# Reordering of the per-head attention loop: output projection, score and attend stages, and the first shared-expert halves at the tail

A Trainium2 kernel in Tile, reviewed for correctness before it was run.

## The reference

~~~python
import numpy as np
import jax
import jax.numpy as jnp
def _softmax(x, axis=-1):
    return jax.nn.softmax(x, axis=axis)
def _gelu(x):
    return jax.nn.gelu(x, approximate=True)
def _silu(x):
    return jax.nn.silu(x)
def _sigmoid(x):
    return jax.nn.sigmoid(x)
def _layernorm(x, axis=-1, eps=1e-05):
    m = jnp.mean(x, axis=axis, keepdims=True)
    v = jnp.var(x, axis=axis, keepdims=True)
    return (x - m) / jnp.sqrt(v + eps)
def _scatter_add(tgt, idx, src, axis=0):
    return tgt.at[idx].add(src)
def _segment_sum(src, seg, n):
    return jax.ops.segment_sum(src, seg, n)
kernel_name = 'mk_xattn_ffn_d1_seqx_r4_092552'
def setup_inputs(seed: int=0):
    np.random.seed(seed)
    _w = jnp.asarray
    def _rec_inputs():
        import jax
        import jax.numpy as jnp
        _rk = jax.random.key(seed)
        x = 7.22e-05 + 1 * jax.random.normal(jax.random.fold_in(_rk, 1), (4, 512, 512), jnp.float32)
        _lenS = 512 - jax.random.randint(jax.random.fold_in(_rk, 7), (4,), 0, max(1, 512 // 4) + 1, jnp.int32)
        _lenS2 = 512 - jax.random.randint(jax.random.fold_in(_rk, 8), (4,), 0, max(1, 512 // 4) + 1, jnp.int32)
        _ctx_1024P = jax.random.normal(jax.random.fold_in(_rk, 11), (4, 16, 256), jnp.float32)
        _ctx_1024c = jax.random.dirichlet(jax.random.fold_in(_rk, 511), 0.3 * jnp.ones((16,), jnp.float32), (4, 512))
        _ctx_1024t = jnp.einsum('bsk,bkd->bsd', _ctx_1024c, _ctx_1024P)
        _ctx_1024t = _ctx_1024t * jax.lax.rsqrt(jnp.mean(jnp.square(_ctx_1024t)) + 1e-12) * 0.953939
        ctx_1024 = 2.81802e-05 + 1.00001 * (_ctx_1024t + 0.3 * jax.random.normal(jax.random.fold_in(_rk, 611), (4, 512, 256), jnp.float32))
        return (x, ctx_1024)
    x, ctx_1024 = _rec_inputs()
    def _L0_xattn_setup():
        import jax, jax.numpy as jnp
        import numpy as np
        key = jax.random.key(seed)
        ks = jax.random.split(key, 6)
        B, L, N, C, D = (8, 128, 512, 256, 128)
        return {'teacher_logits': jax.random.normal(ks[0], (B, L, N), dtype=jnp.float32), 'teacher_features': jax.random.normal(ks[1], (B, N, C), dtype=jnp.float32), 'Wq': jax.random.normal(ks[2], (D, C), dtype=jnp.float32) * (1.0 / np.sqrt(C)), 'bq': jnp.zeros((D,), dtype=jnp.float32), 'Wk': jax.random.normal(ks[3], (D, C), dtype=jnp.float32) * (1.0 / np.sqrt(C)), 'bk': jnp.zeros((D,), dtype=jnp.float32)}
    _L0_xattn_all = _L0_xattn_setup()
    _L0_xattn_in = {k: v for k, v in _L0_xattn_all.items() if k in ('Wq', 'bq', 'Wk', 'bk')}
    del _L0_xattn_all
    def _L0_ffn_setup():
        import jax, jax.numpy as jnp
        import numpy as np
        B, S, D = (2, 512, 512)
        H, HD = (16, 128)
        E, K, I = (16, 6, 352)
        SI = 704
        EPS = 1e-06
        def rmsnorm(x, w):
            v = jnp.mean(jnp.square(x), axis=-1, keepdims=True)
            return x * jax.lax.rsqrt(v + EPS) * w
        key = jax.random.key(seed)
        ks = jax.random.split(key, 14)
        s = 0.02
        return {'hidden_states': jax.random.normal(ks[0], (B, S, D), jnp.float32), 'ln1_w': jnp.ones((D,), jnp.float32), 'ln2_w': jnp.ones((D,), jnp.float32), 'wq': jax.random.normal(ks[1], (D, H * HD), jnp.float32) * s, 'wk': jax.random.normal(ks[2], (D, H * HD), jnp.float32) * s, 'wv': jax.random.normal(ks[3], (D, H * HD), jnp.float32) * s, 'wo': jax.random.normal(ks[4], (H * HD, D), jnp.float32) * s, 'gate_w': jax.random.normal(ks[5], (E, D), jnp.float32) * s, 'eg_w': jax.random.normal(ks[6], (E, I, D), jnp.float32) * s, 'eu_w': jax.random.normal(ks[7], (E, I, D), jnp.float32) * s, 'ed_w': jax.random.normal(ks[8], (E, D, I), jnp.float32) * s, 'sg_w': jax.random.normal(ks[9], (SI, D), jnp.float32) * s, 'su_w': jax.random.normal(ks[10], (SI, D), jnp.float32) * s, 'sd_w': jax.random.normal(ks[11], (D, SI), jnp.float32) * s}
    _L0_ffn_all = _L0_ffn_setup()
    _L0_ffn_in = {k: v for k, v in _L0_ffn_all.items() if k in ('ln1_w', 'ln2_w', 'wq', 'wk', 'wv', 'wo', 'gate_w', 'eg_w', 'eu_w', 'ed_w', 'sg_w', 'su_w', 'sd_w')}
    del _L0_ffn_all
    return {'x': x, 'ctx_1024': ctx_1024, 'L0_xattn_Wq': _L0_xattn_in['Wq'], 'L0_xattn_bq': _L0_xattn_in['bq'], 'L0_xattn_Wk': _L0_xattn_in['Wk'], 'L0_xattn_bk': _L0_xattn_in['bk'], 'L0_ffn_ln1_w': _L0_ffn_in['ln1_w'], 'L0_ffn_ln2_w': _L0_ffn_in['ln2_w'], 'L0_ffn_wq': _L0_ffn_in['wq'], 'L0_ffn_wk': _L0_ffn_in['wk'], 'L0_ffn_wv': _L0_ffn_in['wv'], 'L0_ffn_wo': _L0_ffn_in['wo'], 'L0_ffn_gate_w': _L0_ffn_in['gate_w'], 'L0_ffn_eg_w': _L0_ffn_in['eg_w'], 'L0_ffn_eu_w': _L0_ffn_in['eu_w'], 'L0_ffn_ed_w': _L0_ffn_in['ed_w'], 'L0_ffn_sg_w': _L0_ffn_in['sg_w'], 'L0_ffn_su_w': _L0_ffn_in['su_w'], 'L0_ffn_sd_w': _L0_ffn_in['sd_w']}
def reference(x, ctx_1024, L0_xattn_Wq, L0_xattn_bq, L0_xattn_Wk, L0_xattn_bk, L0_ffn_ln1_w, L0_ffn_ln2_w, L0_ffn_wq, L0_ffn_wk, L0_ffn_wv, L0_ffn_wo, L0_ffn_gate_w, L0_ffn_eg_w, L0_ffn_eu_w, L0_ffn_ed_w, L0_ffn_sg_w, L0_ffn_su_w, L0_ffn_sd_w):
    import jax
    import jax.numpy as jnp
    def _L0_xattn_ref(teacher_logits, teacher_features, Wq, bq, Wk, bk):
        import jax, jax.numpy as jnp
        import numpy as np
        query = jnp.einsum('bnc,dc->bnd', teacher_features, Wq) + bq
        key = jnp.einsum('bnc,dc->bnd', teacher_features, Wk) + bk
        energy = jnp.einsum('bnd,bmd->bnm', query, key)
        attention = jax.nn.softmax(energy, axis=-1)
        x_m = jnp.einsum('bln,bmn->blm', teacher_logits, attention)
        return x_m
    def _L0_ffn_ref(hidden_states, ln1_w, ln2_w, wq, wk, wv, wo, gate_w, eg_w, eu_w, ed_w, sg_w, su_w, sd_w):
        import jax, jax.numpy as jnp
        import numpy as np
        B, S, D = (2, 512, 512)
        H, HD = (16, 128)
        E, K, I = (16, 6, 352)
        SI = 704
        EPS = 1e-06
        def rmsnorm(x, w):
            v = jnp.mean(jnp.square(x), axis=-1, keepdims=True)
            return x * jax.lax.rsqrt(v + EPS) * w
        b, s, d = hidden_states.shape
        x = hidden_states
        h = rmsnorm(x, ln1_w)
        q = (h @ wq).reshape(b, s, H, HD)
        k = (h @ wk).reshape(b, s, H, HD)
        v = (h @ wv).reshape(b, s, H, HD)
        scores = jnp.einsum('bqhd,bkhd->bhqk', q, k) / np.sqrt(HD).astype(np.float32)
        causal = jnp.tril(jnp.ones((s, s), bool))
        scores = jnp.where(causal, scores, jnp.float32(-1000000000.0))
        attn = jax.nn.softmax(scores, axis=-1)
        ao = jnp.einsum('bhqk,bkhd->bqhd', attn, v).reshape(b, s, H * HD) @ wo
        x = x + ao
        h = rmsnorm(x, ln2_w)
        t = h.reshape(-1, d)
        T = t.shape[0]
        logits = t @ gate_w.T
        probs = jax.nn.softmax(logits, axis=-1)
        topv, topi = jax.lax.top_k(probs, K)
        topv = topv / jnp.sum(topv, axis=-1, keepdims=True)
        cw = jnp.zeros((T, E), t.dtype).at[jnp.arange(T)[:, None], topi].add(topv)
        g = jnp.einsum('td,eid->eti', t, eg_w)
        u = jnp.einsum('td,eid->eti', t, eu_w)
        hh = jax.nn.silu(g) * u
        routed = jnp.einsum('eti,edi,te->td', hh, ed_w, cw)
        shared = jax.nn.silu(t @ sg_w.T) * (t @ su_w.T) @ sd_w.T
        out = x + (routed + shared).reshape(b, s, d)
        return out
    x = x + _L0_xattn_ref(_layernorm(x, axis=-1), ctx_1024, L0_xattn_Wq, L0_xattn_bq, L0_xattn_Wk, L0_xattn_bk)
    x = x + _L0_ffn_ref(_layernorm(x, axis=-1), L0_ffn_ln1_w, L0_ffn_ln2_w, L0_ffn_wq, L0_ffn_wk, L0_ffn_wv, L0_ffn_wo, L0_ffn_gate_w, L0_ffn_eg_w, L0_ffn_eu_w, L0_ffn_ed_w, L0_ffn_sg_w, L0_ffn_su_w, L0_ffn_sd_w)
    return x
_drawn_inputs = setup_inputs
def setup_inputs(seed=0):
    import zlib
    import numpy as np
    out = dict(_drawn_inputs(seed))
    spreads = {'L0_xattn_bq': (0.0, 0.1),
     'L0_xattn_bk': (0.0, 2.0),
     'L0_ffn_ln1_w': (1.0, 0.6),
     'L0_ffn_ln2_w': (1.0, 0.6)}
    factors = {'L0_ffn_wq': 8.0,
     'L0_ffn_wk': 8.0,
     'L0_ffn_gate_w': 8.0,
     'L0_ffn_eg_w': 6.943,
     'L0_ffn_eu_w': 6.789,
     'L0_ffn_ed_w': 6.789,
     'L0_ffn_sg_w': 8.0,
     'L0_ffn_su_w': 8.0,
     'L0_ffn_sd_w': 8.0}
    for name, (base, spread) in spreads.items():
        noise = np.random.default_rng([zlib.crc32(name.encode()), seed]).standard_normal(out[name].shape)
        drawn = base * np.exp(spread * noise) if base else spread * noise
        out[name] = jnp.asarray(drawn.astype(out[name].dtype))
    for name, factor in factors.items():
        out[name] = (out[name] * factor).astype(out[name].dtype)
    return out
~~~

## The kernel before

This version passed the check below.

Parts that the change does not touch are left out, as marked.

~~~python
import math
from contextlib import ExitStack
import concourse.bass as bass
import concourse.tile as tile
from concourse import mybir
from concourse.masks import make_identity
from concourse._compat import with_exitstack
F16 = mybir.dt.float16
F32 = mybir.dt.float32
I32 = mybir.dt.int32
U32 = mybir.dt.uint32
AF = mybir.ActivationFunctionType
ALU = mybir.AluOpType
AX = mybir.AxisListType
P = 128
B, S, D = 4, 512, 512
T = B * S
C = D // P
NT = S // P
CC = 256 // P
H, HD = 16, 128
G = 8
HG = H // G
GW = HG * HD
E, K, I = 16, 6, 352
SI = 704
G2 = 2 * I
IP = 3 * P
SR = SI - 5 * P
LB = T // P
CAP = 832
FB = CAP // P
HB = CAP - FB * P
CUTS = (0, FB // 2 * P, CAP)
CW = CAP - CUTS[1]
ON = 60
ROWS = E * T + 1
WS = 256.0
HS = 16.0
VS = 64.0
PS = 4096.0
GS = 8.0
LAG = 1
MLAG = 2
PSC = 1.0 / (HS * WS)
@with_exitstack
def xattn_moe_block_kernel(ctx: ExitStack, tc: tile.TileContext, x, ctxT, wqkx, bqk, ln1, ln2,
                           wqk, wv, wo, gate, ew0, ew1, ed, sgu, sd, out, stop=None):
    nc = tc.nc
    const = ctx.enter_context(tc.tile_pool(name="const", bufs=1))
    hpool = ctx.enter_context(tc.tile_pool(name="hpool", bufs=4))
    dram = ctx.enter_context(tc.tile_pool(name="dram", bufs=1, space=bass.MemoryType.DRAM))
    psum = ctx.enter_context(tc.tile_pool(name="psum", bufs=1, space=bass.MemoryType.PSUM))
    NB = dict(a=3, s=3, w=2)
    def bank(tag, name):
        return psum.tile([P, 512], F32, tag=tag, name=name, bufs=NB[tag])
# ... lines 57 to 63 left out
    def mm3(o, terms, start=True, stop=True, hold=None):
        n = len(terms)
        for j, (lh, ll, rh, rl) in enumerate(terms):
            ins = nc.tensor.matmul(o, lh, rh, start=start and j == 0, stop=False)
            if hold and j == 0:
                after(ins, hold)
            nc.tensor.matmul(o, lh, rl, start=False, stop=False)
            ins = nc.tensor.matmul(o, ll, rh, start=False, stop=stop and j == n - 1)
        return ins
    def flip(o, i):
        return nc.sync.dma_start_transpose(out=o, in_=i)
    def after(ins, first):
        tc.add_manual_dep(ins.ins, first.ins.name,
                          mybir.DependencyInfo(mybir.DependencyClass.NoSync, mybir.DependencyReason.DATA),
                          reason="order on the queue")
    mhalf = const.tile([P, NT], F32, name="mhalf")
# ... lines 80 to 84 left out
    ident = const.tile([P, P], F32, name="ident")
    make_identity(nc, ident)
    tri = const.tile([P, P], F32, name="tri")
# ... lines 88 to 90 left out
    causal = const.tile([P, S], F32, name="causal")
    nc.vector.memset(causal, 0.0)
    nc.vector.tensor_scalar(causal[:, S - P:], tri, -1e9, None, ALU.mult)
    su = const.tile([P, P], F16, name="su")
    nc.vector.tensor_copy(su, tri)
    onesm = const.tile([P, P], F16, name="onesm")
    nc.vector.memset(onesm, 1.0)
    ioi = const.tile([P, E], I32, name="ioi")
    nc.gpsimd.iota(ioi, pattern=[[1, E]], base=0, channel_multiplier=0)
    ioe = const.tile([P, E], F32, name="ioe")
    nc.vector.tensor_copy(ioe, ioi)
    kp1 = const.tile([P, K], F32, name="kp1")
    nc.vector.tensor_scalar(kp1, ioe[:, :K], 1.0, None, ALU.add)
    ebase = const.tile([P, E], F32, name="ebase")
    nc.vector.tensor_scalar(ebase, ioe, float(T), 1.0, ALU.mult, ALU.add)
    iopi = const.tile([P, 1], I32, name="iopi")
    nc.gpsimd.iota(iopi, pattern=[[0, 1]], base=0, channel_multiplier=1)
    iop = const.tile([P, 1], F32, name="iop")
    nc.vector.tensor_copy(iop, iopi)
    hid_d = [dram.tile([P, NT, D], F32, name=f"hid_d{b}") for b in range(B)]
    x1_d = [dram.tile([P, NT, D], F32, name=f"x1_d{b}") for b in range(B)]
    wqk_d = [dram.tile([P, 2048], F16, name=f"wqk_d{h}") for h in range(H)]
    wv_d = [dram.tile([P, 8 * GW], F16, name=f"wv_d{g}") for g in range(G)]
    wo_d = [dram.tile([P, 2 * HG * D], F16, name=f"wo_d{g}") for g in range(G)]
    xs_d = dram.tile([ROWS, 2 * D], F16, name="xs_d")
    r_d = [dram.tile([P, NT, D], F32, name=f"r_d{b}") for b in range(B)]
    y_d = dram.tile([E * CAP + 1, D], F32, name="y_d")
    yo_d = dram.tile([ROWS, D], F32, name="yo_d")
    cw = const.tile([P, B * NT, K], F32, name="cw")
    tid = const.tile([P, B * NT, K], F32, name="tid")
    slot = const.tile([P, B * NT, K], F32, name="slot")
    slotu = const.tile([P, B * NT, K], U32, name="slotu")
    macc = const.tile([P, E], F16, name="macc0")
# ... lines 124 to 129 left out
    rp = rctx.enter_context(tc.tile_pool(name="rp", bufs=1, reuse_waits="tile"))
    h2ps = {}
    bctx = ctx.enter_context(ExitStack())
    def bpool(name, bufs=2):
        return bctx.enter_context(tc.tile_pool(name=name, bufs=bufs, reuse_waits="tile"))
    actx = ctx.enter_context(ExitStack())
    ap_ = actx.enter_context(tc.tile_pool(name="ap", bufs=1, side="right", reuse_waits="tile"))
    at_ = actx.enter_context(tc.tile_pool(name="at", bufs=2, side="right", reuse_waits="tile"))
    asm = actx.enter_context(tc.tile_pool(name="asm", bufs=4, side="right", reuse_waits="tile"))
# ... lines 139 to 148 left out
    def ctx_load(b):
        t = stg.tile([P, 1024], F32, tag="st", name="ct32").rearrange("p (c s) -> p c s", c=CC)
        nc.sync.dma_start(t, ctxT[b])
        return t
    ct0 = ctx_load(0)
    wx32 = at_.tile([P, 2 * CC * P], F32, tag="f", name="wx32")
    nc.sync.dma_start(wx32, wqkx.rearrange("p a c d -> p (a c d)"))
    wxp = ap_.tile([P, 2, 2 * CC * P], F16, name="wxp")
    split(wxp[:, 0], wxp[:, 1], wx32, WS)
    bx = ap_.tile([P, 2], F32, name="bx")
    nc.sync.dma_start(bx, bqk)
    ln1b = ap_.tile([P, D], F32, name="ln1b")
    early_st = {}
    def xattn(b):
        ct32 = ctx_load(b) if b else ct0
        xt = (ap_ if b else x2p).tile([P, NT, D], F32, tag="xt" if b else "x2", name=f"xt{b}")
        nc.sync.dma_start(xt, x[b].rearrange("(t p) d -> p t d", p=P))
        if b == 0:
            nc.sync.dma_start(ln1b, ln1.partition_broadcast(P))
            for nm, src in (("wqk0", wqk[0]), ("wv0", wv[0])):
                t = vp.tile([P, NT, 2, GW], F16, tag="vt", name=f"{nm}_st")
                early_st[nm] = t.rearrange("p t a d -> p (t a d)").bitcast(F32)
                nc.sync.dma_start(early_st[nm], src)
        ctp = ap_.tile([P, 2, CC, S], F16, name="ctp")
        for j, ins in enumerate(split(ctp[:, 0], ctp[:, 1], ct32, HS)):
# ... lines 174 to 179 left out
        def tmp(nm, dt):
            n = 1024 if dt is F16 else S
            if b:
                return at_.tile([P, n], dt, tag="h" if dt is F16 else "f", name=nm)
            i = used[nm] = used.get(nm, -1) + 1
            if nm in ("lx", "hd"):
                if i % 2 == 0:
                    used[nm, 0] = wg.tile([P, 1024], F32, tag="wo", name=nm)
                return used[nm, 0][:, i % 2 * S:(i % 2 + 1) * S]
            pool, tag = spare[nm][i % len(spare[nm])]
            return pool.tile([P, n], dt, tag=tag, name=nm, bufs={"h2": 1, "x1t": 1, "h2p": 4}.get(tag))
        def pair(t):
            return t, t[:, :S], t[:, S:]
        lnp, ptp = ((ap_ if b else ht).tile([P, 2 * C, S], F16, tag=nm if b else "pt", name=f"{nm}{b}")
                    for nm in ("lnp", "ptp"))
        rs = asm.tile([P, NT], F32, name="rs4", bufs=2)
        nb = asm.tile([P, NT], F32, name="nb4", bufs=2)
        def stats():
            mv = asm.tile([P, NT, 2], F32, name="mvs", bufs=2)
            for m in range(NT):
                st = asm.tile([P, 6], F32, name="st")
                ins = nc.vector.bn_stats(st, xt[:, m, :])
                if b == 1 and m == 0:
                    after(ins, zz["hh", 0])
                nc.vector.bn_aggr(mv[:, m, :], st)
# ... lines 205 to 219 left out
        for a in range(2):
            ps = bank("a", f"xq{b}_{a}")
            w0 = [a * CC * P + c * P for c in range(CC)]
            mm3(ps, [(wxp[:, 0, w0[c]:w0[c] + P], wxp[:, 1, w0[c]:w0[c] + P],
                      ctp[:, 0, c, :], ctp[:, 1, c, :]) for c in range(CC)],
                hold=zz["xm", 0, 3] if b == 1 and a >= 1 else None)
            t = ap_.tile([P, 2, S], F16, name=f"xqk{a}", bufs=2)
            qf = tmp("qf", F32)
# ... lines 228 to 230 left out
            split1(t[:, 0], t[:, 1], qf)
            qk.append(t)
        if b == 0:
            after(nc.vector.tensor_scalar(ln1b, ln1b, HS, None, ALU.mult), zz["rs", 0])
        yield
        for m in range(NT):
# ... lines 237 to 244 left out
            nm = asm.tile([P, 1], F32, name="nm")
# ... lines 246 to 249 left out
            sm = asm.tile([P, 1], F32, name="sm")
            nc.scalar.activation(pm, ps, AF.Exp, bias=nm, accum_out=sm)
            rc = asm.tile([P, 1], F32, name="rc")
# ... lines 253 to 258 left out
        hT[b] = hpool.tile([P, 2 * C, S], F16, tag="hT", name=f"hT{b}")
        for t in range(NT):
# ... lines 261 to 264 left out
            nc.vector.scalar_tensor_tensor(xv, ps, 1.0 / (WS * PS), xv, ALU.mult, ALU.add)
            q = nc.gpsimd if b else nc.sync
            q.dma_start(x1_d[b][:, t, :], xv)
            st = asm.tile([P, 6], F32, name="st")
            nc.vector.bn_stats(st, xv)
            mv = asm.tile([P, 2], F32, name="mv")
            nc.vector.bn_aggr(mv, st)
            r2 = asm.tile([P, 2], F32, name="r2")
# ... lines 273 to 278 left out
            nb = asm.tile([P, 1], F32, name="nb")
# ... lines 280 to 283 left out
            if stop == "A":
                nc.sync.dma_start(out[b, tl], hd)
            yield
            hh, hi, lo = pair(tmp("hh", F16))
# ... lines 288 to 300 left out
    ln2b = const.tile([P, D], F32, name="ln2b")
    nc.sync.dma_start(ln2b, ln2.partition_broadcast(P))
    after(nc.vector.tensor_scalar(ln2b, ln2b, HS, None, ALU.mult), zz["sm", 0][1])
    zrow = xp.tile([1, D], F32, tag="x1t", name="zrow", bufs=1)
# ... lines 305 to 307 left out
    g32 = const.tile([P, C * E], F32, name="g32")
    nc.sync.dma_start(g32, gate)
    gtp = const.tile([P, 2, C, E], F16, name="gtp")
    gtf = gtp.rearrange("p a c e -> p a (c e)")
# ... lines 312 to 315 left out
    def shared_pool():
        actx.close()
        sp = ctx.enter_context(tc.tile_pool(name="sp", bufs=1, side="right", reuse_waits="tile"))
        shx["p"] = ctx.enter_context(tc.tile_pool(name="ac0", bufs=1, side="right", reuse_waits="tile"))
        shw = shx["w"] = sp.tile([P, 2, C * 2 * SI], F16, name="shw")
        sdw = shx["d"] = sp.tile([P, 2, 6 * D], F16, name="sdw")
        for j in range(0, C * 2 * SI, 1024):
            pieces.append((shw[:, :, j:min(j + 1024, C * 2 * SI)], sgu[:, j:min(j + 1024, C * 2 * SI)]))
        for j in range(0, 6 * D, 1024):
            pieces.append((sdw[:, :, j:j + 1024], sd[:, j:j + 1024]))
    def fetch(b, pool, tag, n, src, scr, nm):
        w = pool.tile([P, 2, n], F16, tag=tag, name=f"{nm}_{b}")
# ... lines 328 to 333 left out
        else:
            st_ = stg.tile([P, 1024], F32, tag="st", name=f"{nm}_st")
            ins = nc.sync.dma_start(st_[:, :n], src)
            if nm == "wqk1":
                after(ins, zz["hT", 0])
        for j, ins in enumerate(split(w[:, 0], w[:, 1], st_[:, :n], WS)):
            if first:
                after(ins, zz["sm", 0][j])
        ins = (nc.sync if nm == "wqk0" else nc.gpsimd).dma_start(scr, w.rearrange("p a n -> p (a n)"))
        if nm != "wqk0":
            zz["pad"] = ins
# ... lines 345 to 349 left out
    def shared_weights():
        if loaded:
            dst, st_ = loaded.pop()
            for ins in split(dst[:, 0], dst[:, 1], st_, WS):
                pin(ins)
            if not pieces:
                nc.vector.tensor_copy(dst[SR:, 0, D:], dst[:SR, 1, D:])
        if pieces:
            dst, src = pieces.pop(0)
            n = src.shape[1]
            st_ = stg.tile([P, 1024], F32, tag="st", name="shst")[:, :n]
            pin(nc.gpsimd.dma_start(st_, src))
            loaded.append((dst, st_))
    def scatter(n):
        while scat and n:
            tt, k = scat.pop(0)
            ins = nc.gpsimd.indirect_dma_start(
                out=xs_d, out_offset=bass.IndirectOffsetOnAxis(ap=slotu[:, tt, k:k + 1], axis=0),
                in_=h2ps[tt], in_offset=None)
            tc.declare_no_dep(ins.ins, group="scat", reason="the slots differ")
            tc.add_to_no_dep_group("scat", ins.ins)
            scats.append(ins)
            n -= 1
    scats = []
# ... lines 374 to 378 left out
    def route1(b, x2):
        ms = bsm.tile([P, NT], F32, name="rms")
        for t in range(NT):
            sq = xp.tile([P, D], F16, tag="h2", name="rsq", bufs=1)
            nc.scalar.activation(sq, x2[:, t, :], AF.Square, scale=1.0 / math.sqrt(D),
                                 accum_out=ms[:, t:t + 1])
        rr = bsm.tile([P, NT], F32, name="rrs")
        rsqrt(rr, ms, 1e-6)
        h2T[b] = hpool.tile([P, 2 * C, S], F16, tag="hT", name=f"h2T{b}")
        for t in range(NT):
            tt = b * NT + t
            tl = slice(t * P, (t + 1) * P)
            h2 = xp.tile([P, D], F32, tag="h2", name="h2", bufs=1)
            nc.vector.scalar_tensor_tensor(h2, x2[:, t, :], rr[:, t:t + 1], ln2b, ALU.mult, ALU.mult)
            h2p = h2ps[tt] = rp.tile([P, 2 * D], F16, tag="h2p", name="h2p", bufs=4)
            split1(h2p[:, :D], h2p[:, D:], h2, nc.vector if b == B - 1 else nc.gpsimd)
            zz["flip"] = flip(h2T[b][:, :, tl], h2p)
            x1t = xp.tile([P, D], F32, tag="x1t", name="x1t", bufs=1)
# ... lines 397 to 399 left out
    def route2(b):
# ... lines 401 to 412 left out
        mx = rp.tile([P, NT], F32, name="gmx", bufs=1)
        nc.vector.tensor_reduce(mx, lgv, AX.X, ALU.max)
        pr = rp.tile([P, NT, E], F32, name="gpr", bufs=1)
        nc.vector.tensor_tensor(pr, lgv, mx.unsqueeze(2).to_broadcast([P, NT, E]), ALU.subtract)
        nc.scalar.activation(pr, pr, AF.Exp, scale=PSC)
        sm = rp.tile([P, NT], F32, name="gsm", bufs=1)
        nc.vector.tensor_reduce(sm, pr, AX.X, ALU.add)
        rc = rp.tile([P, NT], F32, name="grc", bufs=1)
        nc.vector.reciprocal(rc, sm)
        nc.vector.tensor_tensor(pr, pr, rc.unsqueeze(2).to_broadcast([P, NT, E]), ALU.mult)
        v8 = rp.tile([P, NT, 8], F32, name="v8", bufs=1)
        i8 = rp.tile([P, NT, 8], U32, name="i8", bufs=1)
# ... lines 425 to 427 left out
        sv = rp.tile([P, NT], F32, name="gsv", bufs=1)
        nc.vector.tensor_reduce(sv, v8[:, :, :K], AX.X, ALU.add)
        rv = rp.tile([P, NT], F32, name="grv", bufs=1)
        nc.vector.reciprocal(rv, sv)
        ix = rp.tile([P, NT, K], F32, name="ix", bufs=1)
        nc.vector.tensor_copy(ix, i8[:, :, :K])
        oh = rp.tile([P, NT * K, E], F32, name="oh", bufs=1)
# ... lines 435 to 437 left out
        mf = rp.tile([P, NT, E], F32, name="mf", bufs=1)
        nc.vector.tensor_reduce(mf, oh.rearrange("p (t k) e -> p t e k", k=K), AX.X, ALU.add)
        mm = rp.tile([P, NT, E], F16, name="mm", bufs=1)
        nc.vector.tensor_copy(mm, mf)
        cs = mf
        for sft in (1, 2, 4, 8):
            nx = rp.tile([P, NT, E], F32, name="rcs", bufs=2)
# ... lines 445 to 450 left out
    def route3(b):
# ... lines 452 to 455 left out
        for t in range(NT):
# ... lines 457 to 459 left out
            m2 = const.tile([P, E], F16, name=f"macc{b}_{t}")
            nc.gpsimd.tensor_tensor(m2, macc, mm[:, t, :], ALU.add)
            macc = m2
        rb = rp.tile([P, NT, E], F32, name="rb", bufs=1)
# ... lines 464 to 466 left out
        w4 = rp.tile([P, NT * K, E], F32, name="w4", bufs=1)
# ... lines 468 to 478 left out
        for t in range(NT):
            for k in range(K):
                scat.append((b * NT + t, k))
    x2s, vts, aos, qks, pts = {}, {}, {}, {}, {}
    def values(b, g):
        hb = hT[b]
        wvt = fetch(b, wg, "wv", C * GW, wv[g], wv_d[g], f"wv{g}").rearrange("p a (c d) -> p a c d", c=C)
        vt = vts[b, g] = vp.tile([P, NT, 2, GW], F16, tag="vt", name="vt")
        for t2 in range(0, NT, 2):
            if t2:
                yield
            ps = bank("a", f"v{b}_{g}_{t2}").rearrange("p (t d) -> p t d", t=2)
            for t in range(t2, t2 + 2):
                tl = slice(t * P, (t + 1) * P)
                mm3(ps[:, t - t2], [(hb[:, c, tl], hb[:, C + c, tl], wvt[:, 0, c], wvt[:, 1, c])
                                    for c in range(C)])
            split(vt[:, t2:t2 + 2, 0], vt[:, t2:t2 + 2, 1], ps, VS * PSC)
    def queries(b, h):
        hb = hT[b]
        wt = fetch(b, wp, "wqk", 1024, wqk[h], wqk_d[h], f"wqk{h}").rearrange("p l (a c d) -> p l a c d", a=2, c=C)
        qk = qks[b, h] = []
        pss = [bank("a", f"qk{b}_{h}_{a}") for a in range(2)]
        w = S // 2 if b == h == 0 else S
        for j in range(0, S, w):
            if j:
                yield
            for a in range(2):
                mm3(pss[a][:, j:j + w], [(wt[:, 0, a, c], wt[:, 1, a, c], hb[:, c, j:j + w], hb[:, C + c, j:j + w])
                                         for c in range(C)])
        for a, ps in enumerate(pss):
            t = hq.tile([P, 2, S], F16, tag=f"qk{a}", name=f"qkt{a}")
            split(t[:, 0], t[:, 1], ps, PSC * (4.0 / math.sqrt(HD) if a == 0 else 0.25))
            qk.append(t)
    def scores(b, h):
        qk = qks[b, h]
        pt = pts[b, h] = ht.tile([P, 2 * NT, S], F16, tag="pt", name="pt")
        for t in range(NT):
            w = (t + 1) * P
            tl = slice(t * P, w)
            if t == 2:
                ps = low
            else:
                ps = bank("s", f"sc{b}_{h}_{t}")
            if t == 0:
                low, ps = ps[:, P:], ps[:, :P]
            nc.tensor.matmul(ps[:, :w], qk[0][:, 0, tl], qk[1][:, 0, :w], start=True, stop=False)
            nc.tensor.matmul(ps[:, :w], qk[0][:, 0, tl], qk[1][:, 1, :w], start=False, stop=False)
            nc.tensor.matmul(ps[:, :w], qk[0][:, 1, tl], qk[1][:, 0, :w], start=False, stop=True)
            nm = bsm.tile([P, 1], F32, name="bnm")
            pe = he.tile([P, w], F32, tag=f"pe{t}", name=f"pe{t}")
            nc.vector.tensor_tensor_reduce(pe, ps[:, :w], causal[:, S - w:], -1.0, 3e38, ALU.add, ALU.min, nm)
            sm = bsm.tile([P, 1], F32, name="bsum")
            nc.scalar.activation(pe, pe, AF.Exp, bias=nm, scale=-1.0, accum_out=sm)
            rc = bsm.tile([P, 1], F32, name="brc")
            nc.vector.reciprocal(rc, sm)
            nc.vector.tensor_scalar(rc, rc, PS, None, ALU.mult)
            pn = he.tile([P, 2 * w], F16, tag=f"pn{t}", name=f"pn{t}")
            pv = pn.rearrange("p (k a q) -> p k a q", a=2, q=P)
            split(pv[:, :, 0], pv[:, :, 1], pe.rearrange("p (k q) -> p k q", q=P), rc)
            flip(pt[:, :2 * (t + 1), tl], pn)
    def attend(b, h):
        g, hh = divmod(h, HG)
        vt, pt = vts[b, g], pts[b, h]
        if hh == 0:
            aos[b, g] = vp.tile([P, HG, 2, S], F16, name="ao")
        ao = aos[b, g]
        pv = bank("w", f"av{b}_{h}")
        hl = slice(hh * HD, (hh + 1) * HD)
        for k in range(NT):
            mm3(pv[:, k * P:], [(vt[:, k, 0, hl], vt[:, k, 1, hl], pt[:, 2 * k, k * P:],
                                 pt[:, 2 * k + 1, k * P:])], start=k == 0, stop=k == NT - 1)
        split(ao[:, hh, 0], ao[:, hh, 1], pv, 1.0 / PS)
    def project(b, g):
        if g == 0:
            x2s[b] = x2p.tile([P, NT, D], F32, tag="x2", name="x2")
            nc.gpsimd.dma_start(x2s[b], hid_d[b])
        ao, x2 = aos[b, g], x2s[b]
        wot = fetch(b, wg, "wo", HG * D, wo[g], wo_d[g], f"wo{g}").rearrange("p a (c d) -> p a c d", c=HG)
        for t in range(NT):
            tl = slice(t * P, (t + 1) * P)
            ps = bank("w", f"wo{b}_{g}_{t}")
            mm3(ps, [(ao[:, j, 0, tl], ao[:, j, 1, tl], wot[:, 0, j], wot[:, 1, j]) for j in range(HG)])
            nc.vector.scalar_tensor_tensor(x2[:, t, :], ps, 1.0 / (VS * WS), x2[:, t, :], ALU.mult, ALU.add)
    accs = {}
    def residual(b):
        if b not in accs:
            pool = hpool if b else shx["p"]
            accs[b] = pool.tile([P, NT, D], F32, tag="hT", name=f"acc{b}")
            nc.sync.dma_start(accs[b], r_d[b])
        return accs[b]
    SH = S // 2
    def gate_up(b, half, hid, tmp):
        shw = shx["w"]
        cl = slice(half * SH, (half + 1) * SH)
        hs = hid().rearrange("p (i a s) -> p i a s", i=6, a=2)
        for ic in range(6):
            R = P if ic < 5 else SR
            def proj(ps, a):
                o0 = ic * 8 * P + a * C * P
                mm3(ps, [(shw[:, 0, o0 + c * P:o0 + (c + 1) * P], shw[:, 1, o0 + c * P:o0 + (c + 1) * P],
                          h2T[b][:, c, cl], h2T[b][:, C + c, cl]) for c in range(C)])
            t = tmp()
            sg, hf = t[:, :SH], t[:, SH:]
            pg = bank("a", f"sg{b}_{half}_{ic}")[:, :SH]
            proj(pg, 0)
            nc.scalar.activation(sg[:R], pg[:R], AF.Silu, scale=PSC)
            if ic < 5:
                pu = bank("w", f"su{b}_{half}_{ic}")[:, :SH]
                proj(pu, 1)
                nc.vector.scalar_tensor_tensor(hf[:R], pu, GS * PSC, sg[:R], ALU.mult, ALU.mult)
            else:
                nc.vector.tensor_scalar(hf[:R], pg[R:2 * R], GS * PSC, None, ALU.mult)
                nc.vector.tensor_tensor(hf[:R], hf[:R], sg[:R], ALU.mult)
            split1(hs[:R, ic, 0], hs[:R, ic, 1], hf[:R])
            if ic == 5:
                nc.scalar.activation(hs[R:2 * R, ic, 0], hf[:R], AF.Copy)
        return hs
    def store(tt, acc):
        nc.sync.dma_start(out[tt // NT, (tt % NT) * P:(tt % NT + 1) * P, :], acc)
    def shared_down(b, half, hs, last=False):
        sdw = shx["d"]
        acc = residual(b)
        for t in range(half * NT // 2, (half + 1) * NT // 2):
            tl = slice(t * P - half * SH, (t + 1) * P - half * SH)
            ps = bank("s", f"sy{b}_{t}")
            mm3(ps, [(hs[:, ic, 0, tl], hs[:, ic, 1, tl],
                      sdw[:, 0, ic * D:(ic + 1) * D], sdw[:, 1, ic * D:(ic + 1) * D]) for ic in range(5)], stop=False)
            nc.tensor.matmul(ps, hs[:, 5, 0, tl], sdw[:, 0, 5 * D:], start=False, stop=False)
            nc.tensor.matmul(ps, hs[:SR, 5, 1, tl], sdw[:SR, 0, 5 * D:], start=False, stop=True)
            nc.vector.scalar_tensor_tensor(acc[:, t], ps, 1.0 / (GS * WS), acc[:, t], ALU.mult, ALU.add)
            if last:
                store(b * NT + t, acc[:, t])
    def early():
        return (lambda: ht.tile([P, 2 * NT, S], F16, tag="pt", name="hs0").rearrange("p k s -> p (k s)")[:, :12 * SH],
                lambda: stg.tile([P, 1024], F32, tag="st", name="sg0")[:, :2 * SH])
    NH = B * H
    for n in range(NH + LAG):
        if n < NH:
            b, h = divmod(n, H)
            if h == 0:
                for j in range(1, b + 1):
                    step(j, 99)
                if b == B - 1:
                    shared_pool()
            parts = [queries(b, h)]
            if h % HG == 0:
                parts.append(values(b, h // HG))
            if n == 0:
                parts.reverse()
                for p in parts:
                    next(p)
            for p in parts:
                for _ in p:
                    pass
        m = n - LAG
        if n == NH:
            hs0 = [gate_up(0, 0, *early())]
        if 0 <= m < NH:
            attend(*divmod(m, H))
        if n < NH:
            scores(*divmod(n, H))
        if 0 <= m < NH:
            b, h = divmod(m, H)
            if h % HG == HG - 1 and h // HG != 0:
                if h // HG == 1:
                    project(b, 0)
                project(b, h // HG)
            if n == NH:
                hs0.append(gate_up(0, 1, *early()))
            if h == H - 1:
                route1(b, x2s[b])
                if stop == "B":
                    nc.sync.dma_start(out[b].rearrange("(t p) d -> p t d", p=P), x2s[b])
        if m >= H:
            b, h = divmod(m - H, H)
            if h == 3:
                route2(b)
            elif h == 4:
                route3(b)
            scatter(2)
            shared_weights()
        if H // 2 <= n < H // 2 + E:
            pad_rows(n - H // 2)
        if n < NH:
            b, h = divmod(n, H)
            step(min(b + 1, B - 1), 2 if h < 10 else 1)
    if stop == "B":
        return
    for half in range(2):
        shared_down(0, half, hs0[half])
    bctx.close()
    st2 = ctx.enter_context(tc.tile_pool(name="st2", bufs=2, side="right", reuse_waits="tile"))
    def shared_up(b, half):
        return gate_up(b, half, lambda: st2.tile([P, 12 * SH], F16, name="hs"),
                       lambda: st2.tile([P, 2 * SH], F32, name="sgt"))
    def shared(b, half):
        shared_down(b, half, shared_up(b, half))
    route2(B - 1)
    route3(B - 1)
    scatter(B * NT * K)
    for half in range(2):
        shared(1, half)
    rctx.close()
    xin = ctx.enter_context(tc.tile_pool(name="xin", bufs=3, reuse_waits="tile"))
    mw = ctx.enter_context(tc.tile_pool(name="mw", bufs=2, reuse_waits="tile"))
    mp = ctx.enter_context(tc.tile_pool(name="mp", bufs=2, reuse_waits="tile"))
    ms1 = ctx.enter_context(tc.tile_pool(name="ms1", bufs=1, reuse_waits="tile"))
    GA = G2 - HB
    NA = C * GA
    def part(dsts, src, n, first=False):
        st_ = mw.tile([P, IP * 4], F32, tag="est", name="est", bufs=3)
        src(st_[:, :n])
        o = 0
        for hi, lo in dsts:
            w = math.prod(hi.shape[1:])
            v = st_[:, o:o + w]
            if len(hi.shape) == 3:
                v = v.rearrange("p (a b) -> p a b", a=hi.shape[1])
            for ins in split(hi, lo, v, WS):
                if first:
                    pin(ins)
            o += w
    def weights(load, first=False):
        wt = mw.tile([P, 2, NA], F16, name="wt")
        wb = mw.tile([P, C, 2, HB], F16, name="wb")
        dt = mw.tile([P, 2, 3 * D], F16, name="dt")
        for j in range(2):
            cl, ca = slice(j * 2, j * 2 + 2), slice(j * 2 * GA, (j + 1) * 2 * GA)
            part([(wt[:, 0, ca], wt[:, 1, ca]), (wb[:, cl, 0], wb[:, cl, 1])],
                 lambda o, j=j: load(o, (ew0, ew1)[j]), 2 * G2, first)
        part([(dt[:, 0], dt[:, 1])], lambda o: load(o, ed), 3 * D, first)
        return wt, wb, dt
    def static_weights(e):
        def load(dst, src):
            nc.sync.dma_start(dst, src[e * P:(e + 1) * P, :])
        return weights(load, e == 0)
    cps = bank("s", "cnt")
    nc.tensor.matmul(cps[:, :E], onesm, macc, start=True, stop=True)
    cnt = ms1.tile([P, E], F32, name="cnt")
    nc.vector.tensor_copy(cnt, cps[:, :E])
    NL = LB - FB
    thr = ms1.tile([P, NL], F32, name="thr")
    nc.vector.tensor_scalar(thr, ioe[:, FB:], float(P), float(CAP), ALU.mult, ALU.max)
    gt = ms1.tile([P, E, NL], F32, name="gt")
    nc.vector.tensor_tensor(gt, cnt.unsqueeze(2).to_broadcast([P, E, NL]),
                            thr.unsqueeze(1).to_broadcast([P, E, NL]), ALU.is_gt)
    mt = ms1.tile([P, E], F32, name="mt")
    nc.vector.tensor_reduce(mt, gt, AX.X, ALU.add)
    cs = mt
    for sft in (1, 2, 4, 8):
        nx = ms1.tile([P, E], F32, name=f"cs{sft}")
        nc.vector.tensor_copy(nx[:, :sft], cs[:, :sft])
        nc.vector.tensor_tensor(nx[:, sft:], cs[:, sft:], cs[:, :E - sft], ALU.add)
        cs = nx
    tot = ms1.tile([1, 1], I32, name="tot")
    nc.vector.tensor_copy(tot, cs[0:1, E - 1:E])
    fl = ms1.tile([P, E], F32, name="fl")
    nc.vector.tensor_scalar(fl, cs, iop, None, ALU.is_le)
    ex = ms1.tile([P, 1], F32, name="ex")
    nc.vector.tensor_reduce(ex, fl, AX.X, ALU.add)
    nc.vector.tensor_tensor(fl, fl, mt, ALU.mult)
    eb = ms1.tile([P, 1], F32, name="eb")
    nc.vector.tensor_reduce(eb, fl, AX.X, ALU.add)
    ri = ms1.tile([P, 1], F32, name="ri")
    nc.vector.scalar_tensor_tensor(ri, ex, float(LB), iop, ALU.mult, ALU.add)
    nc.vector.tensor_tensor(ri, ri, eb, ALU.subtract)
    nc.vector.tensor_scalar(ri, ri, float(FB), float(E * LB - 1), ALU.add, ALU.min)
    nc.vector.tensor_scalar(ex, ex, float(E - 1), None, ALU.min)
    def spread(v, base, nm):
        dg = ms1.tile([P, P], F16, tag="dg", name=nm + "d")
        nc.vector.tensor_scalar(dg, ident, v, None, ALU.mult)
        wps = bank("s", nm + "p")
        nc.tensor.matmul(wps[:, :P], onesm, dg, start=True, stop=True)
        wf = ms1.tile([P, P], F32, tag="wf", name=nm + "f")
        nc.vector.tensor_scalar(wf, wps[:, :P], float(P), iop, ALU.mult, ALU.add)
        w = ms1.tile([P, P], U32, name=nm)
        nc.vector.tensor_scalar(w, wf, base, None, ALU.add)
        return w
    wix = spread(ex, 0.0, "wix")
    xix = spread(ri, 1.0, "xix")
    xts = {}
    def rows_in(e, h):
        lo, hi = CUTS[h], CUTS[h + 1]
        t = xts[e, h] = xin.tile([P, 2 * C, hi - lo], F16, tag="xT", name="xT")
        flip(t, xs_d[1 + e * T + lo:1 + e * T + hi, :])
    nxt = static_weights(0)
    rows_in(0, 0)
    rows_in(0, 1)
    for half in range(2):
        shared(2, half)
    sf, tf = (v.rearrange("p t k -> p (t k)") for v in (slot, tid))
    rk, lt = (ms1.tile([P, B * NT * K], F32, name=nm) for nm in ("rkk", "rlt"))
    yru = ms1.tile([P, B * NT, K], U32, name="yru")
    yrc = ms1.tile([P, B * NT, K], U32, name="yrc")
    nc.vector.scalar_tensor_tensor(rk, tf, -float(T), sf, ALU.mult, ALU.add)
    nc.vector.tensor_scalar(lt, rk, float(CAP + 1), None, ALU.is_lt)
    nc.vector.scalar_tensor_tensor(rk, tf, float(CAP), rk, ALU.mult, ALU.add)
    nc.vector.tensor_tensor(rk, rk, lt, ALU.mult)
    nc.vector.tensor_copy(yrc.rearrange("p t k -> p (t k)"), rk)
    nc.vector.tensor_tensor(lt, sf, lt, ALU.mult)
    nc.vector.tensor_tensor(lt, sf, lt, ALU.subtract)
    nc.vector.tensor_copy(yru.rearrange("p t k -> p (t k)"), lt)
    RI = (P, P, I - 2 * P)
    pend = []
    count = [0]
    def gate_up_rows(wt, wb, xT, w, half, tick=lambda: None):
        n = count[0]
        count[0] += 1
        xh, xl = [xT[:, c, :w] for c in range(C)], [xT[:, C + c, :w] for c in range(C)]
        hT = mp.tile([P, 3, 2 * CW], F16, name="hT_e")
# ... lines 789 to 794 left out
        for ic in range(2):
# ... lines 796 to 800 left out
            sg = mp.tile([P, CW], F32, name="sg")[:, :w]
            nc.scalar.activation(sg, pg, AF.Silu, scale=PSC)
            hf = mp.tile([P, CW], F32, name="hf")[:, :w]
# ... lines 804 to 814 left out
        M, Q = P // 2, P // 4
        hf = mp.tile([P, CW], F32, name="hf")[:, :w]
        sa = mp.tile([P, CW], F32, name="sg")[:, :w]
        nc.scalar.activation(sa[M:], pa[:M], AF.Silu, scale=PSC)
        nc.vector.scalar_tensor_tensor(hf[:M], pa[M:], GS * PSC, sa[M:], ALU.mult, ALU.mult)
        sb = mp.tile([P, D], F32, tag="sb", name="sb")[:, :w]
# ... lines 821 to 827 left out
    def down_rows(dt, hT, lo, n, ll, put):
        ps = bank("s", f"y{lo}")
        yt = mp.tile([P, D], F32, name="yt")
# ... lines 831 to 834 left out
        else:
            for ic, R in enumerate(RI):
                for a in range(2):
                    nc.tensor.matmul(ps, hT[:R, ic, lo:lo + 2 * n], dt[:R, a, ic * D:(ic + 1) * D],
                                     start=ic == a == 0, stop=ic == 2 and a == 1)
            y2 = mp.tile([P, D], F32, tag="sb", name="y2")
            nc.scalar.activation(y2[:n], ps[n:], AF.Copy, scale=1.0 / (GS * WS))
            nc.vector.scalar_tensor_tensor(yt[:n], ps[:n], 1.0 / (GS * WS), y2[:n], ALU.mult, ALU.add)
        put(yt[:n])
    def flush(tick=lambda: None):
        while pend:
            down_rows(*pend.pop(0))
            tick()
    def expert(wd, e):
        wt, wb, dt = wd
        def put(r):
            return lambda yt: nc.sync.dma_start(y_d[r:r + yt.shape[0], :], yt)
        for h in range(2):
            w = CUTS[h + 1] - CUTS[h]
            half = w % P
            hT = gate_up_rows(wt, wb, xts.pop((e, h)), w, half, tick)
            flush(tick)
            for lo in range(0, w, P):
                pend.append((dt, hT, lo, min(P, w - lo), w + half + lo, put(1 + e * CAP + CUTS[h] + lo)))
            yield
    def extra(o):
# ... lines 861 to 864 left out
        xg = mp.tile([P, 2 * D], F16, name="xg", bufs=1)
        nc.gpsimd.indirect_dma_start(out=xg, out_offset=None, in_=xs_d,
                                     in_offset=bass.IndirectOffsetOnAxis(ap=xix[:, o:o + 1], axis=0))
        xT = xin.tile([P, 2 * C, P], F16, tag="xT", name="xTo")
# ... lines 869 to 886 left out
    def gather():
        k, idx, src, tt = todo.pop(0)
        yg = place()
        nc.gpsimd.indirect_dma_start(out=yg, out_offset=None, in_=src,
                                     in_offset=bass.IndirectOffsetOnAxis(ap=idx[:, tt, k:k + 1], axis=0))
        gathered.append((k, tt, yg))
        add(ring["keep"])
    def add(keep):
        while len(gathered) > keep:
            k, tt, yg = gathered.pop(0)
            acc = residual(tt // NT)[:, tt % NT]
            pin(nc.vector.scalar_tensor_tensor(acc, yg, cw[:, tt, k:k + 1], acc, ALU.mult, ALU.add))
            if k == K - 1 and tt not in late:
                store(tt, acc)
    def gather_all(keep=None):
# ... lines 902 to 912 left out
    lookahead(lambda: st2.tile([P, 3, D], F32, tag="hs", name="yg"), 3, 4)
    ring["steps"] = 1
    for e in range(E):
        wd = nxt
        for h, _ in enumerate(expert(wd, e)):
            if h == 0 and e > E - K:
                gather_all()
                want(e - (E - K) - 1, yrc, y_d[:1 + e * CAP, :])
# ... lines 921 to 926 left out
    lookahead(lambda: xin.tile([P, 3, D], F32, tag="xT", name="yg"), 3, 7)
# ... lines 928 to 946 left out
def host_layout(i):
# ... lines 948 to 958 left out
    r["wv"] = g("wv").reshape(C, P, G, GW).transpose(2, 1, 0, 3)
    r["wo"] = g("wo").reshape(G, HG, P, D).transpose(0, 2, 1, 3)
    for n in ("wqk", "wv", "wo"):
        r[n] = r[n].reshape(r[n].shape[0], P, -1)
# ... lines 963 to 972 left out
    cols = [w[:, :, j * P:(j + 1) * P].reshape(P, C * P) for j in range(5) for w in (sg, su)]
    cols.append(np.concatenate([sg[:, :, 5 * P:], su[:, :, 5 * P:]], 2).reshape(P, C * P))
    r["sgu"] = np.concatenate(cols, 1)
    r["sd"] = _pc(np.pad(g("sd_w").T, ((0, 6 * P - SI), (0, 0))), 6).reshape(P, 6 * D)
    return {k: np.ascontiguousarray(v) for k, v in r.items()}
_OUTS = [((B, S, D), "float32")]
def kernel(**inputs):
# ... lines 980 to 986 left out
    for name, a in host_layout(inputs).items():
        arrays[f"in_{name}_dram"] = a
        args.append(nc.dram_tensor(f"in_{name}_dram", a.shape, _mybir.dt.from_np(a.dtype), kind="ExternalInput").ap())
    for i, (shape, dtype) in enumerate(_OUTS):
        dt = _mybir.dt.from_np(_np.dtype(dtype))
        args.append(nc.dram_tensor(f"out_{i}_dram", shape, dt, kind="ExternalOutput").ap())
# ... lines 993 to 997 left out
~~~

## The change

The loop over batch and head is rearranged so that the scores of head n are issued before the attend step of head n-1. The output projection of a finished head pair moves to the start of the next trip, carried by a small `ready` list. This gives the tensor engine independent work while the softmax and the transposes of the newest head are in flight. One extra trip drains the last projection and routing step, and the second early shared-expert half moves there to cover the tail.

~~~diff
--- before.py
+++ after.py
@@ -611,9 +611,10 @@
     def early():
         return (lambda: ht.tile([P, 2 * NT, S], F16, tag="pt", name="hs0").rearrange("p k s -> p (k s)")[:, :12 * SH],
                 lambda: stg.tile([P, 1024], F32, tag="st", name="sg0")[:, :2 * SH])
     NH = B * H
-    for n in range(NH + LAG):
+    ready = []
+    for n in range(NH + LAG + 1):
         if n < NH:
             b, h = divmod(n, H)
             if h == 0:
                 for j in range(1, b + 1):
@@ -632,24 +633,27 @@
                     pass
         m = n - LAG
         if n == NH:
             hs0 = [gate_up(0, 0, *early())]
-        if 0 <= m < NH:
-            attend(*divmod(m, H))
+        if n == NH + 1:
+            hs0.append(gate_up(0, 1, *early()))
+        if ready:
+            b, g = ready.pop()
+            if g == 1:
+                project(b, 0)
+            if g:
+                project(b, g)
+            if g == G - 1:
+                route1(b, x2s[b])
+                if stop == "B":
+                    nc.sync.dma_start(out[b].rearrange("(t p) d -> p t d", p=P), x2s[b])
         if n < NH:
             scores(*divmod(n, H))
         if 0 <= m < NH:
             b, h = divmod(m, H)
-            if h % HG == HG - 1 and h // HG != 0:
-                if h // HG == 1:
-                    project(b, 0)
-                project(b, h // HG)
-            if n == NH:
-                hs0.append(gate_up(0, 1, *early()))
-            if h == H - 1:
-                route1(b, x2s[b])
-                if stop == "B":
-                    nc.sync.dma_start(out[b].rearrange("(t p) d -> p t d", p=P), x2s[b])
+            attend(b, h)
+            if h % HG == HG - 1:
+                ready.append((b, h // HG))
         if m >= H:
             b, h = divmod(m - H, H)
             if h == 3:
                 route2(b)
~~~

## The check

The check is the build for the chip, then a run in the instruction-level simulator with its race detector on. The run must end, and the outputs must be finite and agree with the reference within bounds. The ways it can end:

A. it passes
B. a data race: two accesses to the same memory (SBUF, PSUM or DRAM) that nothing orders, a PSUM bank conflict among them
C. a semaphore race: a wait that different increments can meet, or an increment or clear that is not ordered with a wait and can change what the wait sees
D. deadlock or hang: instructions wait on each other for ever, whether the build finds the cycle, the simulator stops, or the run times out
E. NaN or inf turns up in an output or on the way
F. wrong values: finite, but they differ from the reference by more than the check allows
G. a read of memory that was never written or still holds another tile's data, or an access out of bounds
H. the build refuses the kernel: no space, an operand or instruction that the hardware rules do not allow, or a check of the builder such as low-precision accumulation
I. the chip stops the program with an error

## The review, before the run

The arithmetic of each stage is untouched. The risk lies in coverage of the trips and in tiles whose last reader now comes later.

**Trip coverage.** `range(NH + LAG + 1)` gives n = 0..65 and m = -1..64.
- `attend` is guarded by `0 <= m < NH`, so it runs 64 times.
- An entry is appended at odd h, so at most one is pending, and `ready.pop()` runs on the next trip. The last append is (3, 7) at n = 64, popped at n = 65, so nothing is left over.
- g = 0 pops without work. g = 1 runs `project(b, 0)` and `project(b, 1)`. g = 7 also runs `route1`. This is the old set in the old order, so the sums into `x2` are unchanged.
- At n = 65, `m >= H` gives divmod(48, 16) = (3, 0). No `route2` or `route3` is called, `scat` is empty, and the nine shared-weight pieces are long consumed.
- `b, h` is reassigned before each later use, so the `b, g` of the pop does no harm.

**`pt` slots (least trusted place).** `scores(n)` now writes pt(n) before `attend(n-1)` reads pt(n-1), so two must be live.
- The bufs line is not shown. However, `lnp` and `ptp` of batch 0 both sit in `ht` tag "pt", and so do both `hs0` tiles until `shared_down`, so there are at least two slots.
- pt(n) takes the slot of pt(n-2), whose `attend` was issued on trip n-1.
- At the tail, hs0[0] at n = 64 takes pt(62)'s slot. hs0[1] at n = 65 takes pt(63)'s, after `attend(3, 15)` at n = 64. Two slots suffice.

**`ao`.** ao0 comes at n = 1 and ao1 at n = 3. Both are projected at the head of n = 5, before `attend(0, 4)` asks for ao2 in that trip. At most two are live, as before.

**`vt`.** `values` still precedes `attend` in a trip, so two slots hold.

**`x2`.** `route1(b)` reads it at n = 16(b+1)+1. The next `x2` is first written at n = 16(b+1)+5.

**`hT`, four slots.** `h2T[0]`, `hT[2]`, `h2T[1]` and `hT[3]` fit whichever order route and step emit them. `h2T[2]` at n = 49 follows the last read of `hT[2]` at n = 47. `h2T[3]` at n = 65 follows that of `hT[3]` at n = 63. `h2T[0]` lives through `gate_up(0, 1)` with no fifth tile needed.

**`h2p`, four slots.** Batch b scatters two per trip from n = 16(b+1)+5 to 16(b+2). `route1(b+1)` now starts at 16(b+2)+1, after the last scatter. Previously it was emitted before the last two, so this is easier than before. `route2(b)` still follows `route1(b)`, for batches 0 to 2 now by three trips.

**PSUM.** Tags a = 3, s = 3 and w = 2 fill the eight banks, and the change adds none. `scores` uses three s banks with t = 0 and t = 2 sharing one. As the Trainium skill's "PSUM — Partial Sum Buffer" page says, a starting matmul clears status bits and not data, so the t = 0 values survive. Each `attend` and `project` bank is evacuated within its call.

**Ordering.** All tiles and DRAM scratch accesses remain under automatic tracking, except that the kernel declares no dependency among the scatters into `xs_d`, as before. Manual edges run from an earlier instruction to a later one, so the move cannot close a cycle among them. `zz["pad"]` is still set before `pad_rows` at n = 8. Transposes stay on `nc.sync`, one stream, which the skill's "DMA: Bandwidth & Descriptors" page requires for transposes in flight.

**Pools.** `bctx.close()` still follows both `shared_down(0, half, ...)` calls and the last projection. `shared_pool()` stays at n = 48, before `route1(2)`. No tag or tile shape is new, so space is unchanged.

**Numerics and uninitialised reads.** `hs0` has two entries when indexed. `hid_d[b]` is finished by `step(j, 99)` at n = 16b. Every consumer still follows its producer.

What remains is the unseen pool sizes and the body of `pin`, which is only called after earlier routing has been emitted.

A 93%, B 1%, C 0.5%, D 2.5%, E 0.5%, F 1%, G 0.5%, H 0.8%, I 0.2%

Forecast: A.

## The result

The version passed the check. It also gave the right result on a Trainium2 chip.

## An earlier try

An earlier version of this change produced NaN or inf:

~~~text
NonfiniteError: xs_d_135 has 102400 nan elements, 78.125% of the runs that the gather moves
~~~

From that version to this one:

~~~diff
--- before.py
+++ after.py
@@ -22,19 +22,19 @@
 G = 8
 HG = H // G
 GW = HG * HD
 E, K, I = 16, 6, 352
 SI = 704
 G2 = 2 * I
 IP = 3 * P
 SR = SI - 5 * P
 LB = T // P
-CAP = 704
+CAP = 832
 FB = CAP // P
 HB = CAP - FB * P
 CUTS = (0, FB // 2 * P, CAP)
 CW = CAP - CUTS[1]
 ON = 60
 ROWS = E * T + 1
 WS = 256.0
 HS = 16.0
 VS = 64.0
@@ -606,19 +606,20 @@
             nc.tensor.matmul(ps, hs[:, 5, 0, tl], sdw[:, 0, 5 * D:], start=False, stop=False)
             nc.tensor.matmul(ps, hs[:SR, 5, 1, tl], sdw[:SR, 0, 5 * D:], start=False, stop=True)
             nc.vector.scalar_tensor_tensor(acc[:, t], ps, 1.0 / (GS * WS), acc[:, t], ALU.mult, ALU.add)
             if last:
                 store(b * NT + t, acc[:, t])
     def early():
         return (lambda: ht.tile([P, 2 * NT, S], F16, tag="pt", name="hs0").rearrange("p k s -> p (k s)")[:, :12 * SH],
                 lambda: stg.tile([P, 1024], F32, tag="st", name="sg0")[:, :2 * SH])
     NH = B * H
-    for n in range(NH + LAG):
+    ready = []
+    for n in range(NH + LAG + 1):
         if n < NH:
             b, h = divmod(n, H)
             if h == 0:
                 for j in range(1, b + 1):
                     step(j, 99)
                 if b == B - 1:
                     shared_pool()
             parts = [queries(b, h)]
             if h % HG == 0:
@@ -627,34 +628,37 @@
                 parts.reverse()
                 for p in parts:
                     next(p)
             for p in parts:
                 for _ in p:
                     pass
         m = n - LAG
         if n == NH:
             hs0 = [gate_up(0, 0, *early())]
-        if 0 <= m < NH:
-            attend(*divmod(m, H))
+        if n == NH + 1:
+            hs0.append(gate_up(0, 1, *early()))
+        if ready:
+            b, g = ready.pop()
+            if g == 1:
+                project(b, 0)
+            if g:
+                project(b, g)
+            if g == G - 1:
+                route1(b, x2s[b])
+                if stop == "B":
+                    nc.sync.dma_start(out[b].rearrange("(t p) d -> p t d", p=P), x2s[b])
         if n < NH:
             scores(*divmod(n, H))
         if 0 <= m < NH:
             b, h = divmod(m, H)
-            if h % HG == HG - 1 and h // HG != 0:
-                if h // HG == 1:
-                    project(b, 0)
-                project(b, h // HG)
-            if n == NH:
-                hs0.append(gate_up(0, 1, *early()))
-            if h == H - 1:
-                route1(b, x2s[b])
-                if stop == "B":
-                    nc.sync.dma_start(out[b].rearrange("(t p) d -> p t d", p=P), x2s[b])
+            attend(b, h)
+            if h % HG == HG - 1:
+                ready.append((b, h // HG))
         if m >= H:
             b, h = divmod(m - H, H)
             if h == 3:
                 route2(b)
             elif h == 4:
                 route3(b)
             scatter(2)
             shared_weights()
         if H // 2 <= n < H // 2 + E:
~~~

## Why

**What the runs decide.** The version before the change passed with the old loop and `CAP = 832`. By the two printed diffs, the earlier try is that same version with `CAP = 704`: its loop lines are the old ones. It failed with 102400 NaN elements in `xs_d`, so the capacity value brought the NaN and the loop order did not. The version here keeps 832, has the new loop, and passed.

**The NaN.** The gather in `extra` fills `xg`, which is 128 × 1024 = 131072 elements. The 102400 NaN elements are 78.125% of that, the size of 100 rows of 128. With 704, `FB` is 5 and the thresholds from `thr` are 704, 768, 896 and so on. An expert with 796 rows would get a block over rows 768 to 895, of which 28 are written and 100 are not; with 832 it would get no extra block. That fits the figures but is inference, since `pad_rows` and part of `extra` are left out.

**Coverage.** `attend` is still bounded by `0 <= m < NH`, so it runs 64 times. `ready.append((b, h // HG))` fires at odd heads, and the next trip pops it, so at most one entry is waiting. The last pair, (3, 7), is appended at n = 64 and popped at n = 65, which `range(NH + LAG + 1)` supplies. With the old bound, `project(3, 7)`, `route1(3)` and the second `hs0` entry would never be traced, and `hs0[half]` would fail at half = 1 (not run).

**`pt` tiles.** `scores(n)` now precedes the attend of head n-1, so two tiles must be live. pt(n) can take the slot of pt(n-2), whose reader stands on trip n-1. Batch 0 takes `lnp` and `ptp` from the same tag, which points to at least two slots. At the tail, `hs0.append(gate_up(0, 1, *early()))` moved to n = 65, behind `attend(3, 15)` at n = 64. With two slots, leaving it at its new place but on trip 64 would make its tile wait for a reader that stands later in the code (not run).

**`ao` and `x2`.** `ao` for g = 0 and 1 is first written on trips 1 and 3. Both are projected on trip 5, after that trip's queries but before its attend asks for the third. `route1(b)` reads `x2` on trip 16(b+1)+1, and the next `x2` is first written on trip 16(b+1)+5. With two slots, popping after the attend would make the third `ao` at trip 5 wait for readers that stand later in the code (not run).

**`h2p`.** A batch has 24 scatters. For batches 0 to 2 they go two per trip, from trip 16(b+1)+5 to 16(b+2); batch 3 is scattered after the loop. `route1(b+1)` starts one trip later, so its four tiles follow the last scatter in code order.

**PSUM.** No bank tag is added. In `scores`, t = 0 and t = 2 use disjoint columns of one bank, and the t = 0 group is closed before the second opens, so a start flag there cannot spoil it. Tile orders each bank's reuse.

**Not settled.** The pool sizes of `ht`, `vp` and `x2p` and the body of `pin` are left out. The pass shows that they suffice, not by how much.

## On a chip

This version also gave the right result on a Trainium2 chip, so correctness there is shown for that run, while speed is not. A simulator pass by itself need not show every hardware fault. The Trainium skill's "DMA: Bandwidth & Descriptors" page describes two DMA-transpose streams corrupting each other without an error, as measured on trn2. In the code shown, the DMA transposes go through `flip` on `nc.sync`, a single stream.

## The review in hindsight

The forecast was right. The deciding step was to number the trips instead of judging the new order by its shape: the last append at n = 64, the pop at n = 65, and the projections of trip 5 ahead of the third `ao`. It named the `pt` slots as the place of least trust. It closed that point by placing the reader of pt(n-2) on trip n-1, and by inferring two slots from `lnp` and `ptp`, and from the two `hs0` tiles, because the pool line is left out.

The `h2p` count was also sound, and it noticed that the new order is easier than the old one: `route1(b+1)` no longer precedes the last two scatters.

The argument on manual edges was stated briefly but holds for the calls shown: `ins` has just been issued and `first` was recorded in `zz` earlier, so each of these edges points forward in the code. The body of `pin` is not shown.

It did not discuss how the unwritten rows of `xs_d` depend on `CAP`. The change shown does not touch that value and `pad_rows` is left out, so this is no flaw in judging it.

## What to carry to other kernels

When a stage of a software pipeline moves to a later trip, count the trips again: the last pending item needs an extra trip or code after the loop, and each tile whose last reader moved needs its slots recounted against the next first write of its tag. Do the same for early work placed at the tail, since it may share a tag with the loop's last tiles. When a capacity constant changes, check that every row a later gather can fetch is written or padded; here `CAP = 704` alone, on the old loop, brought NaN.
